# A change to a kernel

A Trainium2 kernel in Tile for eight cores. Each change is traced through the code before it is run; then its result is given, and at the end why.

## The reference

~~~python
import numpy as np
import jax
import jax.numpy as jnp
def _softmax(x, axis=-1):
    return jax.nn.softmax(x, axis=axis)
def _gelu(x):
    return jax.nn.gelu(x, approximate=True)
def _silu(x):
    return jax.nn.silu(x)
def _sigmoid(x):
    return jax.nn.sigmoid(x)
def _layernorm(x, axis=-1, eps=1e-05):
    m = jnp.mean(x, axis=axis, keepdims=True)
    v = jnp.var(x, axis=axis, keepdims=True)
    return (x - m) / jnp.sqrt(v + eps)
def _scatter_add(tgt, idx, src, axis=0):
    return tgt.at[idx].add(src)
def _segment_sum(src, seg, n):
    return jax.ops.segment_sum(src, seg, n)
kernel_name = 'mk_xattn_ffn_d1_seqx_r2_340537'
def setup_float32(seed: int=0):
    np.random.seed(seed)
    _w = jnp.asarray
    def _rec_inputs():
        import jax
        import jax.numpy as jnp
        _rk = jax.random.key(0)
        x = -0.000125 + 0.9999 * jax.random.normal(jax.random.fold_in(_rk, 1), (8, 512, 2048), jnp.float32)
        _lenS = 512 - jax.random.randint(jax.random.fold_in(_rk, 7), (8,), 0, max(1, 512 // 4) + 1, jnp.int32)
        _lenS2 = 512 - jax.random.randint(jax.random.fold_in(_rk, 8), (8,), 0, max(1, 512 // 4) + 1, jnp.int32)
        _ctx_4096P = jax.random.normal(jax.random.fold_in(_rk, 11), (8, 16, 2048), jnp.float32)
        _ctx_4096c = jax.random.dirichlet(jax.random.fold_in(_rk, 511), 0.3 * jnp.ones((16,), jnp.float32), (8, 512))
        _ctx_4096t = jnp.einsum('bsk,bkd->bsd', _ctx_4096c, _ctx_4096P)
        _ctx_4096t = _ctx_4096t * jax.lax.rsqrt(jnp.mean(jnp.square(_ctx_4096t)) + 1e-12) * 0.953939
        ctx_4096 = -1.52775e-05 + 0.999936 * (_ctx_4096t + 0.3 * jax.random.normal(jax.random.fold_in(_rk, 611), (8, 512, 2048), jnp.float32))
        return (x, ctx_4096)
    x, ctx_4096 = _rec_inputs()
    def _L0_xattn_setup():
        import jax, jax.numpy as jnp
        import numpy as np
        H = 8
        C = 2
        def _autocorrelation(Q, K, V):
            B, L, D = Q.shape
            d = D // H
            q = Q.reshape(B, L, H, d).transpose(0, 2, 1, 3)
            k = K.reshape(B, L, H, d).transpose(0, 2, 1, 3)
            v = V.reshape(B, L, H, d).transpose(0, 2, 1, 3)
            qf = jnp.fft.fft(q, axis=2)
            kf = jnp.fft.fft(k, axis=2)
            corr = jnp.fft.ifft(qf * jnp.conj(kf), axis=2).real
            topk = int(C * np.log(L))
            w, idx = jax.lax.top_k(corr.transpose(0, 1, 3, 2), topk)
            w = jax.nn.softmax(w, axis=-1)
            pos = jnp.arange(L)[:, None]
            out = jnp.zeros_like(v)
            for i in range(topk):
                g = jnp.minimum(idx[:, :, None, :, i] + pos, L - 1)
                out = out + w[:, :, None, :, i] * jnp.take_along_axis(v, g, axis=2)
            return out.transpose(0, 2, 1, 3).reshape(B, L, D)
        key = jax.random.key(0)
        k1, k2, k3 = jax.random.split(key, 3)
        B, L, D = (16, 256, 2048)
        Q = jax.random.normal(k1, (B, L, D), dtype=jnp.float32)
        K = jax.random.normal(k2, (B, L, D), dtype=jnp.float32)
        V = jax.random.normal(k3, (B, L, D), dtype=jnp.float32)
        return {'Q': Q, 'K': K, 'V': V}
    _L0_xattn_all = _L0_xattn_setup()
    _L0_xattn_in = {k: v for k, v in _L0_xattn_all.items() if k in ()}
    del _L0_xattn_all
    def _L0_ffn_setup():
        import jax, jax.numpy as jnp
        import numpy as np
        key = jax.random.key(0)
        k = jax.random.split(key, 6)
        x = jax.random.normal(k[0], (4, 1024, 2048), jnp.float32)
        W = jax.random.normal(k[1], (2048, 2048), jnp.float32) * 0.02
        bias = jax.random.normal(k[2], (2048,), jnp.float32) * 0.02
        A = jax.random.normal(k[3], (16, 16, 2048), jnp.float32) * 0.02
        Bf = jax.random.normal(k[4], (16, 2048, 16), jnp.float32) * 0.02
        coeffs = jax.random.uniform(k[5], (16,), jnp.float32)
        scales = jnp.full((16,), 0.5, jnp.float32)
        return {'x': x, 'W': W, 'bias': bias, 'A': A, 'Bf': Bf, 'coeffs': coeffs, 'scales': scales}
    _L0_ffn_all = _L0_ffn_setup()
    _L0_ffn_in = {k: v for k, v in _L0_ffn_all.items() if k in ('W', 'bias', 'A', 'Bf', 'coeffs', 'scales')}
    del _L0_ffn_all
    return {'x': x, 'ctx_4096': ctx_4096, 'L0_ffn_W': _L0_ffn_in['W'], 'L0_ffn_bias': _L0_ffn_in['bias'], 'L0_ffn_A': _L0_ffn_in['A'], 'L0_ffn_Bf': _L0_ffn_in['Bf'], 'L0_ffn_coeffs': _L0_ffn_in['coeffs'], 'L0_ffn_scales': _L0_ffn_in['scales']}
def reference_float32(x, ctx_4096, L0_ffn_W, L0_ffn_bias, L0_ffn_A, L0_ffn_Bf, L0_ffn_coeffs, L0_ffn_scales):
    import jax
    import jax.numpy as jnp
    def _L0_xattn_ref(Q, K, V):
        import jax, jax.numpy as jnp
        import numpy as np
        H = 8
        C = 2
        def _autocorrelation(Q, K, V):
            B, L, D = Q.shape
            d = D // H
            q = Q.reshape(B, L, H, d).transpose(0, 2, 1, 3)
            k = K.reshape(B, L, H, d).transpose(0, 2, 1, 3)
            v = V.reshape(B, L, H, d).transpose(0, 2, 1, 3)
            qf = jnp.fft.fft(q, axis=2)
            kf = jnp.fft.fft(k, axis=2)
            corr = jnp.fft.ifft(qf * jnp.conj(kf), axis=2).real
            topk = int(C * np.log(L))
            w, idx = jax.lax.top_k(corr.transpose(0, 1, 3, 2), topk)
            w = jax.nn.softmax(w, axis=-1)
            pos = jnp.arange(L)[:, None]
            out = jnp.zeros_like(v)
            for i in range(topk):
                g = jnp.minimum(idx[:, :, None, :, i] + pos, L - 1)
                out = out + w[:, :, None, :, i] * jnp.take_along_axis(v, g, axis=2)
            return out.transpose(0, 2, 1, 3).reshape(B, L, D)
        return _autocorrelation(Q, K, V)
    def _L0_ffn_ref(x, W, bias, A, Bf, coeffs, scales):
        import jax, jax.numpy as jnp
        import numpy as np
        out = jnp.einsum('bsd,od->bso', x, W) + bias
        xa = jnp.einsum('bsd,erd->ebsr', x, A)
        w = coeffs * scales
        upd = jnp.einsum('ebsr,eor,e->bso', xa, Bf, w)
        return out + upd
    x = x + _L0_xattn_ref(_layernorm(x, axis=-1), ctx_4096, ctx_4096)
    x = x + _L0_ffn_ref(_layernorm(x, axis=-1), L0_ffn_W, L0_ffn_bias, L0_ffn_A, L0_ffn_Bf, L0_ffn_coeffs, L0_ffn_scales)
    return x
_drawn_inputs = setup_float32
def setup_float32(seed=0):
    import zlib
    import numpy as np
    out = dict(_drawn_inputs(seed))
    spreads = {'L0_ffn_scales': (0.5, 0.6)}
    factors = {'L0_ffn_bias': 4.778, 'L0_ffn_coeffs': 2.712}
    for name, (base, spread) in spreads.items():
        noise = np.random.default_rng([zlib.crc32(name.encode()), seed]).standard_normal(out[name].shape)
        drawn = base * np.exp(spread * noise) if base else spread * noise
        out[name] = jnp.asarray(drawn.astype(out[name].dtype))
    for name, factor in factors.items():
        out[name] = (out[name] * factor).astype(out[name].dtype)
    return out
def setup_inputs():
    return {k: jnp.asarray(v).astype(jnp.bfloat16) for k, v in setup_float32(0).items()}
def reference(**inputs):
    out = reference_float32(**{k: v.astype(jnp.float32) for k, v in inputs.items()})
    return jax.tree.map(lambda v: v.astype(jnp.bfloat16), out)
~~~

## The kernel

This version passes the check below.

~~~python
import numpy as np
import concourse.bass as bass
import concourse.tile as tile
from concourse import mybir
from concourse.libnrt import (
    PhysicalAddress,
    get_dma_mask_from_physical,
    logical_to_physical_core_id,
)
BF = mybir.dt.bfloat16
FH = mybir.dt.float16
F32 = mybir.dt.float32
OP = mybir.AluOpType
ACT = mybir.ActivationFunctionType
ENG = mybir.EngineType
GROUPS = [list(range(8))]
P = 128
CORES = ("core_a", "core_b", "hbm")
def input_shard_spec():
    return {
        "x": (CORES, None, None),
        "ctx_4096": (CORES, None, None),
        "L0_ffn_W": (CORES, None),
        "L0_ffn_Bf": (None, CORES, None),
    }
def _bases():
    s = 1 / np.sqrt(512.0)
    ph = np.arange(256)[:, None] - 255.5
    ks = np.concatenate([[256], np.arange(1, 256)])[None, :]
    kn = 2 * np.arange(256)[None, :] + 1
    FC = s * np.cos(2 * np.pi * ks * ph / 512)
    FC[:, 0] = 0
    FS = s * np.sin(2 * np.pi * ks * ph / 512)
    NC = s * np.cos(2 * np.pi * kn * ph / 1024)
    NS = s * np.sin(2 * np.pi * kn * ph / 1024)
    KC = FC.copy()
    KC[:, 0] = 1 / 1024.0
    KC[0, 0] += 0.25
    KCo = np.zeros((128, 128))
    KCo[0, 0] = -0.25
    Dk = 2 * NC.sum(0)
    KN = NC.copy()
    KN[0] -= Dk / 2
    KNo = np.zeros((128, 256))
    KNo[0] = Dk / 2
    tau = np.concatenate([np.arange(256), 511 - np.arange(256)])[None, :]
    wr = np.where(ks.T == 256, 1.0, 2.0)
    c, sn = np.cos(2 * np.pi * ks.T * tau / 512), np.sin(2 * np.pi * ks.T * tau / 512)
    IC, IS = wr * c, -2 * sn
    GC, GS = 0.5 * wr * c, -sn
    GS[0] = 1.0
    HC = np.cos(2 * np.pi * kn.T * tau / 1024)
    HS = -np.sin(2 * np.pi * kn.T * tau / 1024)
    fold = lambda m: m.reshape(2, 128, -1).transpose(1, 0, 2).reshape(128, -1)
    fwd = np.concatenate([fold(m) for m in (FC, FS, KC, NS, KN, NC)] + [KCo, KNo], 1)
    inv = np.concatenate([fold(m) for m in (IC, IS, GC, GS, HC, HS)], 1)
    eye = np.eye(128)
    eyes = np.concatenate([eye, eye, eye, -eye, eye[::-1]], 1)
    return (a.astype(np.float16) for a in (fwd, inv, eyes))
def kernel(tc, ins, outs):
    nc = tc.nc
    x, ctx = ins["x"], ins["ctx_4096"]
    out = outs[0]
    fwd_np, inv_np, eyes_np = _bases()
    fwd_d = nc.inline_tensor(fwd_np, name="fwd_basis")
    inv_d = nc.inline_tensor(inv_np, name="inv_basis")
    eyes_d = nc.inline_tensor(eyes_np, name="eyes")
    NFW = fwd_np.shape[1]
    land = nc.dram_tensor("land", [4, 2, 8, P, 1024], BF)
    from contextlib import ExitStack
    with ExitStack() as es:
        pool = lambda name, bufs=1, **k: es.enter_context(tc.sbuf_pool(name=name, bufs=bufs, **k))
        const = pool("const")
        keep = pool("keep")
        small = pool("small", 4)
        ps2 = es.enter_context(tc.psum_pool(name="ps2", bufs=2))
        ps1 = es.enter_context(tc.psum_pool(name="ps1", bufs=2))
        xt = keep.tile([P, 4, 2048], BF, name="xt")
        x2 = xt[:].bitcast(FH)
        wall = keep.tile([P, 8, 16, 256], BF, name="wall")
        st2 = keep.tile([P, 4, 4, 6], F32, name="st2")
        mv1 = keep.tile([P, 4, 3], F32, name="mv1")
        fwd = const.tile([P, NFW], FH, name="fwd")
        inv = const.tile([P, 6, 2, 512], FH, name="inv")
        eyes = const.tile([P, 640], FH, name="eyes")
        eyeb = const.tile([P, 2, P], BF, name="eyeb")
        xi = const.tile([P, 2], mybir.dt.int32, name="xi")
        ki = const.tile([P, 2, 4], mybir.dt.int32, name="ki")
        bt = const.tile([P, 2, 256], BF, name="bt")
        mids = ExitStack()
        mid = mids.enter_context(tc.sbuf_pool(name="mid", bufs=1))
        dbl = mids.enter_context(tc.sbuf_pool(name="dbl", bufs=2))
        earlys = ExitStack()
        early = earlys.enter_context(tc.sbuf_pool(name="early", bufs=1))
        nc.gpsimd.iota(xi[:], pattern=[[-P, 2]], base=511, channel_multiplier=-1)
        nc.gpsimd.iota(ki[:], pattern=[[-P * 4, 2], [1, 4]], base=2044, channel_multiplier=-4)
        at = bass.IndirectOffsetOnAxis
        for j in range(2):
            nc.sync.dma_start(out=xt[:, j, :], in_=x[0, j * P : (j + 1) * P, :])
            nc.gpsimd.indirect_dma_start(out=xt[:, 2 + j, :], out_offset=None, in_=x[0], in_offset=at(ap=xi[:, j : j + 1], axis=0))
        nc.scalar.dma_start(out=fwd[:], in_=fwd_d[:, :])
        kts = []
        for c in range(4):
            kt = dbl.tile([P, 4, 512], BF, name="kt")
            for j in range(2):
                nc.scalar.dma_start(out=kt[:, j, :], in_=ctx[0, j * P : (j + 1) * P, c * 512 : (c + 1) * 512])
                nc.gpsimd.indirect_dma_start(
                    out=kt[:, 2 + j, :],
                    out_offset=None,
                    in_=ctx[0].rearrange("r (c f) -> (r c) f", c=4),
                    in_offset=at(ap=ki[:, j, c : c + 1], axis=0),
                )
            kts.append(kt)
        nc.sync.dma_start(out=eyes[:], in_=eyes_d[:, :])
        nc.sync.dma_start(out=inv[:], in_=inv_d[:, :].rearrange("p (m t f) -> p m t f", m=6, t=2))
        wsl = early.tile([P, 2, 2048], BF, name="wsl")
        al = early.tile([P, 2, 2048], BF, name="al")
        bfl = early.tile([P, 2, 256], BF, name="bfl")
        cw = small.tile([P, 2, 2], BF, name="cw")
        wmine = early.tile([P, 16, 256], BF, name="wmine")
        W, A, Bf = ins["L0_ffn_W"], ins["L0_ffn_A"], ins["L0_ffn_Bf"]
        nc.gpsimd.dma_start(out=wsl[:], in_=W[:, :].rearrange("(h p) d -> p h d", p=P))
        nc.gpsimd.dma_start(out=al[:], in_=A[:, :, :].rearrange("e r d -> (e r) d").rearrange("(h p) d -> p h d", p=P))
        for h in range(2):
            nc.sync.dma_start(
                out=bfl[:, h, :].rearrange("p (e r) -> p e r", e=16),
                in_=Bf[:, h * P : (h + 1) * P, :].rearrange("e o r -> o e r"),
            )
            for i, nm in enumerate(("L0_ffn_coeffs", "L0_ffn_scales")):
                src = ins[nm][h * 8 : (h + 1) * 8].unsqueeze(1).unsqueeze(2).to_broadcast([8, 16, 1])
                nc.sync.dma_start(out=cw[:, h, i : i + 1], in_=src)
        nc.vector.tensor_copy(eyeb[:, 0, :], eyes[:, 0:P])
        nc.vector.tensor_copy(eyeb[:, 1, :], eyes[:, 512:640])
        wv = small.tile([P, 2], F32, name="wv")
        nc.vector.tensor_tensor(out=wv[:], in0=cw[:, :, 0], in1=cw[:, :, 1], op=OP.mult)
        for g in range(2):
            pt = ps1.tile([P, 2, P], BF, name="pt", tag="corr")
            for h in range(2):
                nc.tensor.transpose(pt[:, h, :], bfl[:, h, g * P : (g + 1) * P], eyeb[:, 0, :])
            nc.vector.tensor_scalar(out=bt[:, g, :].rearrange("p (h q) -> p h q", h=2), in0=pt[:], scalar1=wv[:, g : g + 1], scalar2=None, op0=OP.mult)
        for j in range(16):
            pw = ps1.tile([P, 256], F32, name="pw", tag="conv")
            ds = slice(j * P, (j + 1) * P)
            for g in range(2):
                nc.tensor.matmul(pw[:], lhsT=al[:, g, ds], rhs=bt[:, g, :], start=(g == 0), stop=False)
            for h in range(2):
                nc.tensor.matmul(pw[:, h * P : (h + 1) * P], lhsT=wsl[:, h, ds], rhs=eyeb[:, 0, :], start=False, stop=(h == 1))
            nc.scalar.copy(wmine[:, j, :], pw[:])
        with tc.collective(replica_groups=GROUPS, shared_outs=[wall[:]], sems=1) as cc:
            inc = cc.remote_dma_broadcast_einops(
                wall[:].rearrange("p r j o -> p r (j o)"),
                wmine[:].rearrange("p j o -> p (j o)"),
                remote_sem=cc.sems[0],
                repeat="R p f -> S p R f",
            )
            cc.wait_inc(cc.sems[0], inc, acquire=[wall[:]])
        eps = const.tile([P, 1], F32, name="eps")
        nc.vector.memset(eps[:], 1e-5)
        def stats_to(mv, st):
            nc.vector.bn_aggr(out=mv[:, 0:2], in_=st)
            nc.scalar.activation(mv[:, 2:3], mv[:, 1:2], ACT.Sqrt, bias=eps[:], scale=1.0)
            nc.vector.reciprocal(mv[:, 2:3], mv[:, 2:3])
        for j in range(4):
            st = small.tile([P, 4, 6], F32, name="st")
            for c in range(4):
                nc.vector.bn_stats(out=st[:, c, :], in_=xt[:, j, c * 512 : (c + 1) * 512])
            stats_to(mv1[:, j], st[:])
        earlys.close()
        lates = ExitStack()
        late = lates.enter_context(tc.sbuf_pool(name="late", bufs=1, reuse_waits="tile"))
        FC, FS, KC, NS, KN, NCW = range(6)
        fb = lambda m, t, f: fwd[:, m * 512 + t * 256 + f * P : m * 512 + t * 256 + (f + 1) * P]
        kco = fwd[:, 3072:3200]
        kno = lambda f: fwd[:, 3200 + f * P : 3200 + (f + 1) * P]
        IC, IS, GC, GS, HC, HS = range(6)
        def dft(dst, m, src, extra=None, extra_src=None):
            ps = ps2.tile([P, 2, 512], F32, name="dftps", tag="a")
            for f in range(2):
                ex = extra(f) if extra else None
                for t in range(2):
                    nc.tensor.matmul(ps[:, f, :], lhsT=fb(m, t, f), rhs=src[:, t, :], start=(t == 0), stop=(t == 1 and ex is None))
                if ex is not None:
                    nc.tensor.matmul(ps[:, f, :], lhsT=ex, rhs=extra_src, start=False, stop=True)
            nc.scalar.copy(dst, ps[:])
        def cmul(dst, ac, as_, bc, bs, n):
            t = late.tile([P, 4, 512], FH, name="cm")[:, 0:n]
            nc.vector.tensor_tensor(out=dst[:, 0], in0=ac, in1=bc, op=OP.mult)
            nc.vector.tensor_tensor(out=t, in0=as_, in1=bs, op=OP.mult)
            nc.vector.tensor_tensor(out=dst[:, 0], in0=dst[:, 0], in1=t, op=OP.add)
            t = late.tile([P, 4, 512], FH, name="cm")[:, 0:n]
            nc.vector.tensor_tensor(out=dst[:, 1], in0=ac, in1=bs, op=OP.mult)
            nc.vector.tensor_tensor(out=t, in0=as_, in1=bc, op=OP.mult)
            nc.vector.tensor_tensor(out=dst[:, 1], in0=dst[:, 1], in1=t, op=OP.subtract)
        for c in range(4):
            cs = slice(c * 512, (c + 1) * 512)
            ke = mid.tile([P, 2, 512], FH, name="ke")
            ko = mid.tile([P, 2, 512], FH, name="ko")
            qe = mid.tile([P, 2, 512], FH, name="qe")
            qo = mid.tile([P, 2, 512], FH, name="qo")
            kt = kts[c]
            xn = mid.tile([P, 4, 512], FH, name="xn")
            for j in range(4):
                nc.vector.tensor_scalar(out=xn[:, j, :], in0=xt[:, j, cs], scalar1=mv1[:, j, 0:1], scalar2=mv1[:, j, 2:3], op0=OP.subtract, op1=OP.mult)
            nc.vector.tensor_tensor(out=ke[:], in0=kt[:, 0:2, :], in1=kt[:, 2:4, :], op=OP.add)
            nc.vector.tensor_tensor(out=ko[:], in0=kt[:, 0:2, :], in1=kt[:, 2:4, :], op=OP.subtract)
            kc = dbl.tile([P, 4, 512], FH, name="kc")
            ks = dbl.tile([P, 4, 512], FH, name="ks")
            dft(kc[:, 0:2], KC, ke, lambda f: kco if f == 0 else None, ko[:, 0, :])
            dft(ks[:, 0:2], FS, ko)
            dft(kc[:, 2:4], KN, ke, kno, ko[:, 0, :])
            dft(ks[:, 2:4], NS, ko)
            nc.vector.tensor_tensor(out=qe[:], in0=xn[:, 0:2, :], in1=xn[:, 2:4, :], op=OP.add)
            nc.vector.tensor_tensor(out=qo[:], in0=xn[:, 0:2, :], in1=xn[:, 2:4, :], op=OP.subtract)
            qc = mid.tile([P, 2, 512], FH, name="qc")
            qs = mid.tile([P, 2, 512], FH, name="qs")
            dft(qc[:], FC, qe)
            dft(qs[:], FS, qo)
            S = dbl.tile([P, 2, 2, 512], FH, name="S")
            cmul(S, qc[:], qs[:], kc[:, 0:2], ks[:, 0:2], 2)
            wf = late.tile([P, 4, 512], FH, name="wf")
            for ct in range(4):
                tsl = slice(ct * P, (ct + 1) * P)
                cp = ps1.tile([P, 512], F32, name="cp", tag="corr")
                for i in range(4):
                    m, f = divmod(i, 2)
                    nc.tensor.matmul(cp[:], lhsT=S[:, m, f, tsl], rhs=inv[:, IC + m, f, :], start=(i == 0), stop=(i == 3))
                m8 = small.tile([P, 8], F32, name="m8")
                n8 = small.tile([P, 8], F32, name="n8")
                nm = small.tile([P, 2], F32, name="nm")
                rest = mid.tile([P, 512], F32, name="rest")
                ex = dbl.tile([P, 512], FH, name="ex")
                wt = dbl.tile([P, 512], FH, name="wt")
                dd = dbl.tile([P, 512], FH, name="dd")
                nc.vector.max(out=m8[:], in_=cp[:])
                nc.vector.tensor_scalar(out=nm[:, 0:1], in0=m8[:, 0:1], scalar1=-1.0, scalar2=None, op0=OP.mult)
                nc.scalar.activation(ex[:], cp[:], ACT.Exp, bias=nm[:, 0:1], scale=1.0)
                nc.vector.match_replace(out=rest[:], in_to_replace=m8[:], in_values=cp[:], imm_value=-3.0e38)
                nc.vector.max(out=n8[:], in_=rest[:])
                nc.vector.scalar_tensor_tensor(out=wt[:], in0=cp[:], scalar=n8[:, 3:4], in1=ex[:], op0=OP.is_ge, op1=OP.mult, accum_out=nm[:, 1:2])
                nc.vector.reciprocal(nm[:, 1:2], nm[:, 1:2])
                nc.gpsimd.tensor_scalar(out=dd[:], in0=eyes[:, 0:512], scalar1=nm[:, 1:2], scalar2=None, op0=OP.mult)
                wp = ps1.tile([P, 4, P], F32, name="wp", tag="corr")
                for t in range(2):
                    o2 = wp[:, 2 * t : 2 * t + 2, :]
                    nc.tensor.matmul(o2, lhsT=wt[:, t * P : (t + 1) * P], rhs=dd[:, 0:256], start=True, stop=False)
                    nc.tensor.matmul(o2, lhsT=wt[:, 256 + t * P : 256 + (t + 1) * P], rhs=dd[:, 256:512], start=False, stop=True)
                nc.scalar.copy(wf[:, :, tsl], wp[:])
            wfr = wf[:].rearrange("p (t e) c -> p e t c", e=2)
            wc = late.tile([P, 4, 512], FH, name="wc")
            ws = late.tile([P, 4, 512], FH, name="ws")
            dft(wc[:, 0:2], FC, wfr[:, 0])
            dft(ws[:, 0:2], FS, wfr[:, 1])
            dft(wc[:, 2:4], NCW, wfr[:, 0])
            dft(ws[:, 2:4], NS, wfr[:, 1])
            pr = late.tile([P, 2, 4, 512], FH, name="pr")
            cmul(pr, kc[:], ks[:], wc[:], ws[:], 4)
            nc.gpsimd.tensor_copy(pr[0:1, 1, 0, :], kc[0:1, 0, :])
            for l in range(4):
                ls = slice(l * P, (l + 1) * P)
                cv = ps1.tile([P, 512], F32, name="cv", tag="conv")
                nc.tensor.matmul(cv[:], lhsT=eyeb[:, 0, :], rhs=xt[:, l, cs], start=True, stop=False)
                for i, (m, q, f) in enumerate((m, q, f) for q in (0, 2) for m in range(2) for f in range(2)):
                    nc.tensor.matmul(cv[:], lhsT=inv[:, GC + q + m, f, ls], rhs=pr[:, m, q + f, :], start=False, stop=(i == 7))
                nc.scalar.copy(x2[:, l, cs], cv[:])
                nc.vector.bn_stats(out=st2[:, l, c, :], in_=cv[:])
        lates.close()
        mids.close()
        work = pool("work", 2, reuse_waits="tile")
        bias = work.tile([P, 2048], BF, name="bias")
        nc.sync.dma_start(out=bias[:], in_=ins["L0_ffn_bias"][:].partition_broadcast(P))
        with tc.collective(replica_groups=GROUPS, shared_outs=[land[:]], sems=8) as cc:
            for l in range(4):
                mv = small.tile([P, 3], F32, name="mv2")
                stats_to(mv, st2[:, l])
                xb = work.tile([P, 2048], BF, name="xb")
                nc.vector.tensor_scalar(out=xb[:], in0=x2[:, l, :], scalar1=mv[:, 0:1], scalar2=mv[:, 2:3], op0=OP.subtract, op1=OP.mult)
                nc.gpsimd.tensor_tensor(out=x2[:, l, :], in0=x2[:, l, :], in1=bias[:], op=OP.add)
                xT = work.tile([P, 16, P], BF, name="xT")
                flip = l // 2
                lo = l if not flip else 5 - l
                for h in range(2):
                    tp = ps2.tile([P, 8, P], F32, name="tp", tag="a")
                    for j in range(8):
                        js = slice((h * 8 + j) * P, (h * 8 + j + 1) * P)
                        nc.tensor.matmul(tp[:, j, :], lhsT=xb[:, js], rhs=eyeb[:, flip, :], start=True, stop=True)
                    nc.scalar.copy(xT[:, h * 8 : h * 8 + 8, :], tp[:])
                for oh in range(2):
                    ob = work.tile([P, 1024], BF, name="ob")
                    for o2 in range(2):
                        oc = oh * 2 + o2
                        fp = ps1.tile([P, 512], F32, name="fp", tag="conv")
                        for j in range(16):
                            nc.tensor.matmul(fp[:].rearrange("p (r o) -> p r o", r=2), lhsT=xT[:, j, :], rhs=wall[:, 2 * oc : 2 * oc + 2, j, :], start=(j == 0), stop=(j == 15 and not flip))
                        res, dst = x2[:, l, oc * 512 : (oc + 1) * 512], ob[:, o2 * 512 : (o2 + 1) * 512]
                        if flip:
                            nc.tensor.matmul(fp[:], lhsT=eyes[:, 512:640], rhs=res, start=False, stop=True)
                            nc.vector.tensor_copy(dst, fp[:])
                        else:
                            nc.vector.tensor_tensor(out=dst, in0=fp[:], in1=res, op=OP.add)
                    sem = cc.sems[l * 2 + oh]
                    for arm in tc.SwitchCoreId([ENG.Pool, ENG.SP], n=128):
                        r = arm.logical % 8
                        base = arm.logical - r
                        phys = lambda q: logical_to_physical_core_id(base + q, arm.node_id_4, trn_type="TRN2")
                        if r == 0:
                            if l == 0 and oh == 0:
                                cc.wait_entry_barrier(synchronizes=[land[:]])
                            tot = sum(bin(get_dma_mask_from_physical(phys(q), arm.pa.phys)).count("1") for q in range(1, 8))
                            nc.sync.dma_start(out=out[0, lo * P : (lo + 1) * P, oh * 1024 : (oh + 1) * 1024], in_=ob[:])
                            cc.wait_inc(sem, tot, acquire=[land[l, oh]])
                            for q in range(1, 8):
                                nc.sync.dma_start(out=out[q, lo * P : (lo + 1) * P, oh * 1024 : (oh + 1) * 1024], in_=land[l, oh, q])
                        else:
                            dp = PhysicalAddress.from_phys(phys(0), node_id=arm.node_id_4)
                            cc.remote_dma(
                                land[l, oh, r],
                                ob[:],
                                remote_sem=sem,
                                pid=dp.pnc,
                                routing_id=dp.rid,
                                dma_engine_mask=get_dma_mask_from_physical(arm.pa.phys, dp.phys),
                            )
~~~

## The check

Each version is built for the chip and then run in the instruction-level simulator with its race detector on. The run must end, and the outputs must be finite and agree with the reference within bounds. A version can fail by a data race, a semaphore race, a deadlock, NaN or inf, wrong values, a read of memory that it has not written, or a refusal by the build. The simulator fills memory that was never written with NaN and refuses most reads of bytes that still belong to an earlier tile. Tile gives a tile its slot at its first write; tiles of one tag take their slots in the order in which the code first writes them, while other ready work may be reordered; a deadlock over slots is found when the kernel is built.

## Change 1, to the kernel above

~~~diff
--- before.py
+++ after.py
@@ -45,12 +45,12 @@
     KNo[0] = Dk / 2
     tau = np.concatenate([np.arange(256), 511 - np.arange(256)])[None, :]
     wr = np.where(ks.T == 256, 1.0, 2.0)
-    c, sn = np.cos(2 * np.pi * ks.T * tau / 512), np.sin(2 * np.pi * ks.T * tau / 512)
-    IC, IS = wr * c, -2 * sn
-    GC, GS = 0.5 * wr * c, -sn
+    IC, IS = wr * np.cos(2 * np.pi * ks.T * tau / 512), -2 * np.sin(2 * np.pi * ks.T * tau / 512)
+    l = np.arange(512)[None, :]
+    GC, GS = 0.5 * wr * np.cos(2 * np.pi * ks.T * l / 512), -np.sin(2 * np.pi * ks.T * l / 512)
     GS[0] = 1.0
-    HC = np.cos(2 * np.pi * kn.T * tau / 1024)
-    HS = -np.sin(2 * np.pi * kn.T * tau / 1024)
+    HC = np.cos(2 * np.pi * kn.T * l / 1024)
+    HS = -np.sin(2 * np.pi * kn.T * l / 1024)
     fold = lambda m: m.reshape(2, 128, -1).transpose(1, 0, 2).reshape(128, -1)
     fwd = np.concatenate([fold(m) for m in (FC, FS, KC, NS, KN, NC)] + [KCo, KNo], 1)
     inv = np.concatenate([fold(m) for m in (IC, IS, GC, GS, HC, HS)], 1)
@@ -60,6 +60,7 @@
 def kernel(tc, ins, outs):
     nc = tc.nc
     x, ctx = ins["x"], ins["ctx_4096"]
+    W, A, Bf = ins["L0_ffn_W"], ins["L0_ffn_A"], ins["L0_ffn_Bf"]
     out = outs[0]
     fwd_np, inv_np, eyes_np = _bases()
     fwd_d = nc.inline_tensor(fwd_np, name="fwd_basis")
@@ -73,101 +74,53 @@
         const = pool("const")
         keep = pool("keep")
         small = pool("small", 4)
-        ps2 = es.enter_context(tc.psum_pool(name="ps2", bufs=2))
-        ps1 = es.enter_context(tc.psum_pool(name="ps1", bufs=2))
+        pss = ExitStack()
+        ps2 = pss.enter_context(tc.psum_pool(name="ps2", bufs=2))
+        ps1 = pss.enter_context(tc.psum_pool(name="ps1", bufs=2))
+        mids = ExitStack()
+        mid = mids.enter_context(tc.sbuf_pool(name="mid", bufs=1))
+        dbl = mids.enter_context(tc.sbuf_pool(name="dbl", bufs=2))
         xt = keep.tile([P, 4, 2048], BF, name="xt")
         x2 = xt[:].bitcast(FH)
-        wall = keep.tile([P, 8, 16, 256], BF, name="wall")
-        st2 = keep.tile([P, 4, 4, 6], F32, name="st2")
-        mv1 = keep.tile([P, 4, 3], F32, name="mv1")
+        wall = keep.tile([P, 8, 16, 256], FH, name="wall")
+        wmine = keep.tile([P, 16, 256], FH, name="wmine")
         fwd = const.tile([P, NFW], FH, name="fwd")
         inv = const.tile([P, 6, 2, 512], FH, name="inv")
         eyes = const.tile([P, 640], FH, name="eyes")
         eyeb = const.tile([P, 2, P], BF, name="eyeb")
+        bt = const.tile([P, 2, 256], FH, name="bt")
+        eps = const.tile([P, 1], F32, name="eps")
         xi = const.tile([P, 2], mybir.dt.int32, name="xi")
         ki = const.tile([P, 2, 4], mybir.dt.int32, name="ki")
-        bt = const.tile([P, 2, 256], BF, name="bt")
-        mids = ExitStack()
-        mid = mids.enter_context(tc.sbuf_pool(name="mid", bufs=1))
-        dbl = mids.enter_context(tc.sbuf_pool(name="dbl", bufs=2))
-        earlys = ExitStack()
-        early = earlys.enter_context(tc.sbuf_pool(name="early", bufs=1))
+        s1 = const.tile([P, 4, 4], F32, name="s1")
+        s2 = const.tile([P, 4, 4], F32, name="s2")
+        mv1 = const.tile([P, 4, 2], F32, name="mv1")
+        rs1 = const.tile([P, 4], F32, name="rs1")
+        nc.gpsimd.iota(ki[:], pattern=[[-P * 4, 2], [1, 4]], base=2044, channel_multiplier=-4)
         nc.gpsimd.iota(xi[:], pattern=[[-P, 2]], base=511, channel_multiplier=-1)
-        nc.gpsimd.iota(ki[:], pattern=[[-P * 4, 2], [1, 4]], base=2044, channel_multiplier=-4)
         at = bass.IndirectOffsetOnAxis
-        for j in range(2):
-            nc.sync.dma_start(out=xt[:, j, :], in_=x[0, j * P : (j + 1) * P, :])
-            nc.gpsimd.indirect_dma_start(out=xt[:, 2 + j, :], out_offset=None, in_=x[0], in_offset=at(ap=xi[:, j : j + 1], axis=0))
-        nc.scalar.dma_start(out=fwd[:], in_=fwd_d[:, :])
-        kts = []
-        for c in range(4):
+        def load_ctx(c):
             kt = dbl.tile([P, 4, 512], BF, name="kt")
             for j in range(2):
-                nc.scalar.dma_start(out=kt[:, j, :], in_=ctx[0, j * P : (j + 1) * P, c * 512 : (c + 1) * 512])
+                nc.sync.dma_start(out=kt[:, j, :], in_=ctx[0, j * P : (j + 1) * P, c * 512 : (c + 1) * 512])
                 nc.gpsimd.indirect_dma_start(
                     out=kt[:, 2 + j, :],
                     out_offset=None,
                     in_=ctx[0].rearrange("r (c f) -> (r c) f", c=4),
                     in_offset=at(ap=ki[:, j, c : c + 1], axis=0),
                 )
-            kts.append(kt)
+            return kt
+        kts = [load_ctx(0)]
+        nc.scalar.dma_start(out=fwd[:], in_=fwd_d[:, :])
+        for j in range(2):
+            nc.sync.dma_start(out=xt[:, j, :], in_=x[0, j * P : (j + 1) * P, :])
+            nc.gpsimd.indirect_dma_start(out=xt[:, 2 + j, :], out_offset=None, in_=x[0], in_offset=at(ap=xi[:, j : j + 1], axis=0))
         nc.sync.dma_start(out=eyes[:], in_=eyes_d[:, :])
-        nc.sync.dma_start(out=inv[:], in_=inv_d[:, :].rearrange("p (m t f) -> p m t f", m=6, t=2))
-        wsl = early.tile([P, 2, 2048], BF, name="wsl")
-        al = early.tile([P, 2, 2048], BF, name="al")
-        bfl = early.tile([P, 2, 256], BF, name="bfl")
-        cw = small.tile([P, 2, 2], BF, name="cw")
-        wmine = early.tile([P, 16, 256], BF, name="wmine")
-        W, A, Bf = ins["L0_ffn_W"], ins["L0_ffn_A"], ins["L0_ffn_Bf"]
-        nc.gpsimd.dma_start(out=wsl[:], in_=W[:, :].rearrange("(h p) d -> p h d", p=P))
-        nc.gpsimd.dma_start(out=al[:], in_=A[:, :, :].rearrange("e r d -> (e r) d").rearrange("(h p) d -> p h d", p=P))
-        for h in range(2):
-            nc.sync.dma_start(
-                out=bfl[:, h, :].rearrange("p (e r) -> p e r", e=16),
-                in_=Bf[:, h * P : (h + 1) * P, :].rearrange("e o r -> o e r"),
-            )
-            for i, nm in enumerate(("L0_ffn_coeffs", "L0_ffn_scales")):
-                src = ins[nm][h * 8 : (h + 1) * 8].unsqueeze(1).unsqueeze(2).to_broadcast([8, 16, 1])
-                nc.sync.dma_start(out=cw[:, h, i : i + 1], in_=src)
+        nc.sync.dma_start(out=inv[:, 0:2], in_=inv_d[:, 0:2048].rearrange("p (m t f) -> p m t f", m=2, t=2))
+        kts.append(load_ctx(1))
+        nc.vector.memset(eps[:], 1e-5)
         nc.vector.tensor_copy(eyeb[:, 0, :], eyes[:, 0:P])
         nc.vector.tensor_copy(eyeb[:, 1, :], eyes[:, 512:640])
-        wv = small.tile([P, 2], F32, name="wv")
-        nc.vector.tensor_tensor(out=wv[:], in0=cw[:, :, 0], in1=cw[:, :, 1], op=OP.mult)
-        for g in range(2):
-            pt = ps1.tile([P, 2, P], BF, name="pt", tag="corr")
-            for h in range(2):
-                nc.tensor.transpose(pt[:, h, :], bfl[:, h, g * P : (g + 1) * P], eyeb[:, 0, :])
-            nc.vector.tensor_scalar(out=bt[:, g, :].rearrange("p (h q) -> p h q", h=2), in0=pt[:], scalar1=wv[:, g : g + 1], scalar2=None, op0=OP.mult)
-        for j in range(16):
-            pw = ps1.tile([P, 256], F32, name="pw", tag="conv")
-            ds = slice(j * P, (j + 1) * P)
-            for g in range(2):
-                nc.tensor.matmul(pw[:], lhsT=al[:, g, ds], rhs=bt[:, g, :], start=(g == 0), stop=False)
-            for h in range(2):
-                nc.tensor.matmul(pw[:, h * P : (h + 1) * P], lhsT=wsl[:, h, ds], rhs=eyeb[:, 0, :], start=False, stop=(h == 1))
-            nc.scalar.copy(wmine[:, j, :], pw[:])
-        with tc.collective(replica_groups=GROUPS, shared_outs=[wall[:]], sems=1) as cc:
-            inc = cc.remote_dma_broadcast_einops(
-                wall[:].rearrange("p r j o -> p r (j o)"),
-                wmine[:].rearrange("p j o -> p (j o)"),
-                remote_sem=cc.sems[0],
-                repeat="R p f -> S p R f",
-            )
-            cc.wait_inc(cc.sems[0], inc, acquire=[wall[:]])
-        eps = const.tile([P, 1], F32, name="eps")
-        nc.vector.memset(eps[:], 1e-5)
-        def stats_to(mv, st):
-            nc.vector.bn_aggr(out=mv[:, 0:2], in_=st)
-            nc.scalar.activation(mv[:, 2:3], mv[:, 1:2], ACT.Sqrt, bias=eps[:], scale=1.0)
-            nc.vector.reciprocal(mv[:, 2:3], mv[:, 2:3])
-        for j in range(4):
-            st = small.tile([P, 4, 6], F32, name="st")
-            for c in range(4):
-                nc.vector.bn_stats(out=st[:, c, :], in_=xt[:, j, c * 512 : (c + 1) * 512])
-            stats_to(mv1[:, j], st[:])
-        earlys.close()
-        lates = ExitStack()
-        late = lates.enter_context(tc.sbuf_pool(name="late", bufs=1, reuse_waits="tile"))
         FC, FS, KC, NS, KN, NCW = range(6)
         fb = lambda m, t, f: fwd[:, m * 512 + t * 256 + f * P : m * 512 + t * 256 + (f + 1) * P]
         kco = fwd[:, 3072:3200]
@@ -182,33 +135,35 @@
                 if ex is not None:
                     nc.tensor.matmul(ps[:, f, :], lhsT=ex, rhs=extra_src, start=False, stop=True)
             nc.scalar.copy(dst, ps[:])
-        def cmul(dst, ac, as_, bc, bs, n):
-            t = late.tile([P, 4, 512], FH, name="cm")[:, 0:n]
-            nc.vector.tensor_tensor(out=dst[:, 0], in0=ac, in1=bc, op=OP.mult)
-            nc.vector.tensor_tensor(out=t, in0=as_, in1=bs, op=OP.mult)
-            nc.vector.tensor_tensor(out=dst[:, 0], in0=dst[:, 0], in1=t, op=OP.add)
-            t = late.tile([P, 4, 512], FH, name="cm")[:, 0:n]
-            nc.vector.tensor_tensor(out=dst[:, 1], in0=ac, in1=bs, op=OP.mult)
-            nc.vector.tensor_tensor(out=t, in0=as_, in1=bc, op=OP.mult)
-            nc.vector.tensor_tensor(out=dst[:, 1], in0=dst[:, 1], in1=t, op=OP.subtract)
-        for c in range(4):
-            cs = slice(c * 512, (c + 1) * 512)
+        def cmul(dst, tmp, ac, as_, bc, bs):
+            tt = nc.vector.tensor_tensor
+            tt(out=dst[:, 0], in0=ac, in1=bc, op=OP.mult)
+            tt(out=tmp, in0=as_, in1=bs, op=OP.mult)
+            tt(out=dst[:, 0], in0=dst[:, 0], in1=tmp, op=OP.add)
+            tt(out=dst[:, 1], in0=ac, in1=bs, op=OP.mult)
+            tt(out=tmp, in0=as_, in1=bc, op=OP.mult)
+            tt(out=dst[:, 1], in0=dst[:, 1], in1=tmp, op=OP.subtract)
+        K, Q = [None] * 4, [None] * 4
+        def stage_k(c):
+            kt = kts[c]
             ke = mid.tile([P, 2, 512], FH, name="ke")
             ko = mid.tile([P, 2, 512], FH, name="ko")
-            qe = mid.tile([P, 2, 512], FH, name="qe")
-            qo = mid.tile([P, 2, 512], FH, name="qo")
-            kt = kts[c]
-            xn = mid.tile([P, 4, 512], FH, name="xn")
-            for j in range(4):
-                nc.vector.tensor_scalar(out=xn[:, j, :], in0=xt[:, j, cs], scalar1=mv1[:, j, 0:1], scalar2=mv1[:, j, 2:3], op0=OP.subtract, op1=OP.mult)
-            nc.vector.tensor_tensor(out=ke[:], in0=kt[:, 0:2, :], in1=kt[:, 2:4, :], op=OP.add)
-            nc.vector.tensor_tensor(out=ko[:], in0=kt[:, 0:2, :], in1=kt[:, 2:4, :], op=OP.subtract)
+            nc.gpsimd.tensor_tensor(out=ke[:], in0=kt[:, 0:2, :], in1=kt[:, 2:4, :], op=OP.add)
+            nc.gpsimd.tensor_tensor(out=ko[:], in0=kt[:, 0:2, :], in1=kt[:, 2:4, :], op=OP.subtract)
             kc = dbl.tile([P, 4, 512], FH, name="kc")
             ks = dbl.tile([P, 4, 512], FH, name="ks")
             dft(kc[:, 0:2], KC, ke, lambda f: kco if f == 0 else None, ko[:, 0, :])
             dft(ks[:, 0:2], FS, ko)
             dft(kc[:, 2:4], KN, ke, kno, ko[:, 0, :])
             dft(ks[:, 2:4], NS, ko)
+            K[c] = kc, ks
+        def stage_q(c):
+            cs = slice(c * 512, (c + 1) * 512)
+            xn = mid.tile([P, 4, 512], FH, name="xn")
+            qe = mid.tile([P, 2, 512], FH, name="qe")
+            qo = mid.tile([P, 2, 512], FH, name="qo")
+            for j in range(4):
+                nc.vector.tensor_scalar(out=xn[:, j, :], in0=xt[:, j, cs], scalar1=mv1[:, j, 0:1], scalar2=rs1[:, j : j + 1], op0=OP.subtract, op1=OP.mult)
             nc.vector.tensor_tensor(out=qe[:], in0=xn[:, 0:2, :], in1=xn[:, 2:4, :], op=OP.add)
             nc.vector.tensor_tensor(out=qo[:], in0=xn[:, 0:2, :], in1=xn[:, 2:4, :], op=OP.subtract)
             qc = mid.tile([P, 2, 512], FH, name="qc")
@@ -216,7 +171,12 @@
             dft(qc[:], FC, qe)
             dft(qs[:], FS, qo)
             S = dbl.tile([P, 2, 2, 512], FH, name="S")
-            cmul(S, qc[:], qs[:], kc[:, 0:2], ks[:, 0:2], 2)
+            kc, ks = K[c]
+            cm = mid.tile([P, 2, 512], FH, name="cq")
+            cmul(S, cm[:], qc[:], qs[:], kc[:, 0:2], ks[:, 0:2])
+            Q[c] = S
+        def stage_b(c):
+            S = Q[c]
             wf = late.tile([P, 4, 512], FH, name="wf")
             for ct in range(4):
                 tsl = slice(ct * P, (ct + 1) * P)
@@ -230,7 +190,7 @@
                 rest = mid.tile([P, 512], F32, name="rest")
                 ex = dbl.tile([P, 512], FH, name="ex")
                 wt = dbl.tile([P, 512], FH, name="wt")
-                dd = dbl.tile([P, 512], FH, name="dd")
+                wn = dbl.tile([P, 512], FH, name="wn")
                 nc.vector.max(out=m8[:], in_=cp[:])
                 nc.vector.tensor_scalar(out=nm[:, 0:1], in0=m8[:, 0:1], scalar1=-1.0, scalar2=None, op0=OP.mult)
                 nc.scalar.activation(ex[:], cp[:], ACT.Exp, bias=nm[:, 0:1], scale=1.0)
@@ -238,13 +198,17 @@
                 nc.vector.max(out=n8[:], in_=rest[:])
                 nc.vector.scalar_tensor_tensor(out=wt[:], in0=cp[:], scalar=n8[:, 3:4], in1=ex[:], op0=OP.is_ge, op1=OP.mult, accum_out=nm[:, 1:2])
                 nc.vector.reciprocal(nm[:, 1:2], nm[:, 1:2])
-                nc.gpsimd.tensor_scalar(out=dd[:], in0=eyes[:, 0:512], scalar1=nm[:, 1:2], scalar2=None, op0=OP.mult)
-                wp = ps1.tile([P, 4, P], F32, name="wp", tag="corr")
+                nc.scalar.mul(wn[:], wt[:], nm[:, 1:2])
+                wp = ps1.tile([P, 4, P], F32, name="wp", tag="conv")
                 for t in range(2):
                     o2 = wp[:, 2 * t : 2 * t + 2, :]
-                    nc.tensor.matmul(o2, lhsT=wt[:, t * P : (t + 1) * P], rhs=dd[:, 0:256], start=True, stop=False)
-                    nc.tensor.matmul(o2, lhsT=wt[:, 256 + t * P : 256 + (t + 1) * P], rhs=dd[:, 256:512], start=False, stop=True)
+                    nc.tensor.matmul(o2, lhsT=wn[:, t * P : (t + 1) * P], rhs=eyes[:, 0:256], start=True, stop=False)
+                    nc.tensor.matmul(o2, lhsT=wn[:, 256 + t * P : 256 + (t + 1) * P], rhs=eyes[:, 256:512], start=False, stop=True)
                 nc.scalar.copy(wf[:, :, tsl], wp[:])
+            return wf
+        def stage_c(c, wf):
+            cs = slice(c * 512, (c + 1) * 512)
+            kc, ks = K[c]
             wfr = wf[:].rearrange("p (t e) c -> p e t c", e=2)
             wc = late.tile([P, 4, 512], FH, name="wc")
             ws = late.tile([P, 4, 512], FH, name="ws")
@@ -253,50 +217,139 @@
             dft(wc[:, 2:4], NCW, wfr[:, 0])
             dft(ws[:, 2:4], NS, wfr[:, 1])
             pr = late.tile([P, 2, 4, 512], FH, name="pr")
-            cmul(pr, kc[:], ks[:], wc[:], ws[:], 4)
+            cm = late.tile([P, 4, 512], FH, name="cm")
+            cmul(pr, cm[:], kc[:], ks[:], wc[:], ws[:])
             nc.gpsimd.tensor_copy(pr[0:1, 1, 0, :], kc[0:1, 0, :])
             for l in range(4):
                 ls = slice(l * P, (l + 1) * P)
+                src = l if l < 2 else 5 - l
                 cv = ps1.tile([P, 512], F32, name="cv", tag="conv")
-                nc.tensor.matmul(cv[:], lhsT=eyeb[:, 0, :], rhs=xt[:, l, cs], start=True, stop=False)
+                nc.tensor.matmul(cv[:], lhsT=eyeb[:, l // 2, :], rhs=xt[:, src, cs], start=True, stop=False)
                 for i, (m, q, f) in enumerate((m, q, f) for q in (0, 2) for m in range(2) for f in range(2)):
                     nc.tensor.matmul(cv[:], lhsT=inv[:, GC + q + m, f, ls], rhs=pr[:, m, q + f, :], start=False, stop=(i == 7))
-                nc.scalar.copy(x2[:, l, cs], cv[:])
-                nc.vector.bn_stats(out=st2[:, l, c, :], in_=cv[:])
+                sq = dbl.tile([P, 512], FH, name="sq")
+                yield nc.scalar.activation(sq[:], cv[:], ACT.Square, accum_out=s2[:, l, c : c + 1]), l, cv
+        def c_out(c, gen):
+            cs = slice(c * 512, (c + 1) * 512)
+            for _, l, cv in gen:
+                nc.scalar.activation(x2o[:, l if l < 2 else 5 - l, cs], cv[:], ACT.Identity, accum_out=s1[:, l, c : c + 1])
+        stage_k(0)
+        for j in range(4):
+            if j < 2:
+                st = small.tile([P, 4, 6], F32, name="st")
+                for c in range(4):
+                    nc.vector.bn_stats(out=st[:, c, :], in_=xt[:, j, c * 512 : (c + 1) * 512])
+                nc.vector.bn_aggr(out=mv1[:, j, :], in_=st[:])
+            else:
+                sm = small.tile([P, 2], F32, name="sm")
+                jk = mid.tile([P, 2048], FH, name="jk")
+                nc.scalar.activation(jk[:], xt[:, j, :], ACT.Square, accum_out=sm[:, 1:2])
+                nc.scalar.activation(jk[:], xt[:, j, :], ACT.Identity, accum_out=sm[:, 0:1])
+                nc.vector.tensor_scalar(out=sm[:], in0=sm[:], scalar1=1 / 2048.0, scalar2=None, op0=OP.mult)
+                nc.vector.tensor_copy(mv1[:, j, 0:1], sm[:, 0:1])
+                nc.vector.tensor_tensor(out=mv1[:, j, 1:2], in0=sm[:, 0:1], in1=sm[:, 0:1], op=OP.mult)
+                nc.vector.tensor_tensor(out=mv1[:, j, 1:2], in0=sm[:, 1:2], in1=mv1[:, j, 1:2], op=OP.subtract)
+        nc.scalar.activation(rs1[:], mv1[:, :, 1], ACT.Sqrt, bias=eps[:], scale=1.0)
+        nc.vector.reciprocal(rs1[:], rs1[:])
+        stage_q(0)
+        earlys = ExitStack()
+        early = earlys.enter_context(tc.sbuf_pool(name="early", bufs=1))
+        wa = early.tile([P, 4, 2048], BF, name="wa")
+        bfl = small.tile([P, 2, 256], BF, name="bfl", bufs=1)
+        cw = small.tile([P, 2, 2], BF, name="cw", bufs=1)
+        wv = small.tile([P, 2], F32, name="wv", bufs=1)
+        wm = small.tile([P, 4], F32, name="wm", bufs=1)
+        nc.sync.dma_start(out=wa[:, 0:2, :], in_=W[:, :].rearrange("(h p) d -> p h d", p=P))
+        nc.sync.dma_start(out=wa[:, 2:4, :], in_=A[:, :, :].rearrange("e r d -> (e r) d").rearrange("(h p) d -> p h d", p=P))
+        for h in range(2):
+            nc.sync.dma_start(
+                out=bfl[:, h, :].rearrange("p (e r) -> p e r", e=16),
+                in_=Bf[:, h * P : (h + 1) * P, :].rearrange("e o r -> o e r"),
+            )
+            for i, nm in enumerate(("L0_ffn_coeffs", "L0_ffn_scales")):
+                src = ins[nm][h * 8 : (h + 1) * 8].unsqueeze(1).unsqueeze(2).to_broadcast([8, 16, 1])
+                nc.sync.dma_start(out=cw[:, h, i : i + 1], in_=src)
+        nc.sync.dma_start(out=inv[:, 2:6], in_=inv_d[:, 2048:6144].rearrange("p (m t f) -> p m t f", m=4, t=2))
+        nc.vector.tensor_tensor(out=wv[:], in0=cw[:, :, 0], in1=cw[:, :, 1], op=OP.mult)
+        wac = wa[:].bitcast(FH)
+        for i in range(4):
+            jk = mid.tile([P, 2048], FH, name="jk")
+            nc.scalar.activation(jk[:], wa[:, i, :], ACT.Identity, accum_out=wm[:, i : i + 1])
+        nc.vector.tensor_scalar(out=wm[:], in0=wm[:], scalar1=1 / 2048.0, scalar2=None, op0=OP.mult)
+        for i in range(4):
+            nc.vector.tensor_scalar(out=wac[:, i, :], in0=wa[:, i, :], scalar1=wm[:, i : i + 1], scalar2=None, op0=OP.subtract)
+        for g in range(2):
+            pt = ps1.tile([P, 2, P], BF, name="pt", tag="corr")
+            for h in range(2):
+                nc.tensor.transpose(pt[:, h, :], bfl[:, h, g * P : (g + 1) * P], eyeb[:, 0, :])
+            nc.vector.tensor_scalar(out=bt[:, g, :].rearrange("p (h q) -> p h q", h=2), in0=pt[:], scalar1=wv[:, g : g + 1], scalar2=None, op0=OP.mult)
+        for j in range(0, 16, 4):
+            pw = ps2.tile([P, 4, 256], F32, name="pw", tag="a")
+            for k in range(4):
+                ds = slice((j + k) * P, (j + k + 1) * P)
+                for g in range(2):
+                    nc.tensor.matmul(pw[:, k, :], lhsT=wac[:, 2 + g, ds], rhs=bt[:, g, :], start=(g == 0), stop=False)
+                for h in range(2):
+                    nc.tensor.matmul(pw[:, k, h * P : (h + 1) * P], lhsT=wac[:, h, ds], rhs=eyes[:, 0:P], start=False, stop=(h == 1))
+            nc.scalar.copy(wmine[:, j : j + 4, :], pw[:])
+        with tc.collective(replica_groups=GROUPS, shared_outs=[wall[:]], sems=1) as cc:
+            inc = cc.remote_dma_broadcast_einops(
+                wall[:].rearrange("p r j o -> p r (j o)"),
+                wmine[:].rearrange("p j o -> p (j o)"),
+                remote_sem=cc.sems[0],
+                repeat="R p f -> S p R f",
+            )
+            cc.wait_inc(cc.sems[0], inc, acquire=[wall[:]])
+        earlys.close()
+        lates = ExitStack()
+        late = lates.enter_context(tc.sbuf_pool(name="late", bufs=1, reuse_waits="tile"))
+        x2o = x2
+        wfs = [None] * 4
+        wfs[0] = stage_b(0)
+        for c in range(4):
+            if c < 3:
+                if c > 0:
+                    kts.append(load_ctx(c + 1))
+                stage_k(c + 1)
+                stage_q(c + 1)
+            c_out(c, stage_c(c, wfs[c]))
+            if c < 3:
+                wfs[c + 1] = stage_b(c + 1)
         lates.close()
         mids.close()
+        pss.close()
         work = pool("work", 2, reuse_waits="tile")
-        bias = work.tile([P, 2048], BF, name="bias")
+        psx = es.enter_context(tc.psum_pool(name="psx", bufs=2, reuse_waits="tile"))
+        psf = es.enter_context(tc.psum_pool(name="psf", bufs=4, reuse_waits="tile"))
+        bias = work.tile([P, 2048], BF, name="bias", bufs=1)
         nc.sync.dma_start(out=bias[:], in_=ins["L0_ffn_bias"][:].partition_broadcast(P))
         with tc.collective(replica_groups=GROUPS, shared_outs=[land[:]], sems=8) as cc:
             for l in range(4):
-                mv = small.tile([P, 3], F32, name="mv2")
-                stats_to(mv, st2[:, l])
-                xb = work.tile([P, 2048], BF, name="xb")
-                nc.vector.tensor_scalar(out=xb[:], in0=x2[:, l, :], scalar1=mv[:, 0:1], scalar2=mv[:, 2:3], op0=OP.subtract, op1=OP.mult)
-                nc.gpsimd.tensor_tensor(out=x2[:, l, :], in0=x2[:, l, :], in1=bias[:], op=OP.add)
-                xT = work.tile([P, 16, P], BF, name="xT")
-                flip = l // 2
-                lo = l if not flip else 5 - l
+                mv = small.tile([P, 4], F32, name="mv2")
+                nc.vector.reduce_sum(mv[:, 0:1], s1[:, l, :], axis=mybir.AxisListType.X)
+                nc.vector.reduce_sum(mv[:, 1:2], s2[:, l, :], axis=mybir.AxisListType.X)
+                nc.vector.tensor_scalar(out=mv[:, 0:2], in0=mv[:, 0:2], scalar1=1 / 2048.0, scalar2=None, op0=OP.mult)
+                nc.vector.tensor_tensor(out=mv[:, 2:3], in0=mv[:, 0:1], in1=mv[:, 0:1], op=OP.mult)
+                nc.vector.tensor_tensor(out=mv[:, 2:3], in0=mv[:, 1:2], in1=mv[:, 2:3], op=OP.subtract)
+                nc.scalar.activation(mv[:, 3:4], mv[:, 2:3], ACT.Sqrt, bias=eps[:], scale=1.0)
+                nc.vector.reciprocal(mv[:, 3:4], mv[:, 3:4])
+                xT = work.tile([P, 16, P], FH, name="xT")
                 for h in range(2):
-                    tp = ps2.tile([P, 8, P], F32, name="tp", tag="a")
+                    tp = psx.tile([P, 8, P], FH, name="tp")
                     for j in range(8):
                         js = slice((h * 8 + j) * P, (h * 8 + j + 1) * P)
-                        nc.tensor.matmul(tp[:, j, :], lhsT=xb[:, js], rhs=eyeb[:, flip, :], start=True, stop=True)
+                        nc.tensor.transpose(tp[:, j, :], x2[:, l if l < 2 else 5 - l, js], eyes[:, 0:P])
                     nc.scalar.copy(xT[:, h * 8 : h * 8 + 8, :], tp[:])
+                xb = work.tile([P, 2048], FH, name="xb")
+                nc.gpsimd.tensor_tensor(out=xb[:], in0=x2[:, l if l < 2 else 5 - l, :], in1=bias[:], op=OP.add)
                 for oh in range(2):
                     ob = work.tile([P, 1024], BF, name="ob")
                     for o2 in range(2):
                         oc = oh * 2 + o2
-                        fp = ps1.tile([P, 512], F32, name="fp", tag="conv")
+                        fp = psf.tile([P, 512], F32, name="fp")
                         for j in range(16):
-                            nc.tensor.matmul(fp[:].rearrange("p (r o) -> p r o", r=2), lhsT=xT[:, j, :], rhs=wall[:, 2 * oc : 2 * oc + 2, j, :], start=(j == 0), stop=(j == 15 and not flip))
-                        res, dst = x2[:, l, oc * 512 : (oc + 1) * 512], ob[:, o2 * 512 : (o2 + 1) * 512]
-                        if flip:
-                            nc.tensor.matmul(fp[:], lhsT=eyes[:, 512:640], rhs=res, start=False, stop=True)
-                            nc.vector.tensor_copy(dst, fp[:])
-                        else:
-                            nc.vector.tensor_tensor(out=dst, in0=fp[:], in1=res, op=OP.add)
+                            nc.tensor.matmul(fp[:].rearrange("p (r o) -> p r o", r=2), lhsT=xT[:, j, :], rhs=wall[:, 2 * oc : 2 * oc + 2, j, :], start=(j == 0), stop=(j == 15))
+                        nc.vector.scalar_tensor_tensor(out=ob[:, o2 * 512 : (o2 + 1) * 512], in0=fp[:], scalar=mv[:, 3:4], in1=xb[:, oc * 512 : (oc + 1) * 512], op0=OP.mult, op1=OP.add)
                     sem = cc.sems[l * 2 + oh]
                     for arm in tc.SwitchCoreId([ENG.Pool, ENG.SP], n=128):
                         r = arm.logical % 8
@@ -306,10 +359,10 @@
                             if l == 0 and oh == 0:
                                 cc.wait_entry_barrier(synchronizes=[land[:]])
                             tot = sum(bin(get_dma_mask_from_physical(phys(q), arm.pa.phys)).count("1") for q in range(1, 8))
-                            nc.sync.dma_start(out=out[0, lo * P : (lo + 1) * P, oh * 1024 : (oh + 1) * 1024], in_=ob[:])
+                            nc.sync.dma_start(out=out[0, l * P : (l + 1) * P, oh * 1024 : (oh + 1) * 1024], in_=ob[:])
                             cc.wait_inc(sem, tot, acquire=[land[l, oh]])
                             for q in range(1, 8):
-                                nc.sync.dma_start(out=out[q, lo * P : (lo + 1) * P, oh * 1024 : (oh + 1) * 1024], in_=land[l, oh, q])
+                                nc.sync.dma_start(out=out[q, l * P : (l + 1) * P, oh * 1024 : (oh + 1) * 1024], in_=land[l, oh, q])
                         else:
                             dp = PhysicalAddress.from_phys(phys(0), node_id=arm.node_id_4)
                             cc.remote_dma(
~~~

### Trace

1. Hunks in order.
- `_bases`: GC, GS, HC, HS use `l` in place of the folded `tau`; IC, IS keep `tau`.
- Setup: the two PSUM pools go under `pss`; `mid`/`dbl` open earlier; `wall`, `wmine`, `bt` become fp16; `wmine` moves to `keep`; `s1`, `s2`, `rs1` are new.
- Loads: `load_ctx(c)` is called on demand over `kt`'s two slots; `inv` arrives in two DMAs.
- `cmul` takes its scratch tile; the chunk loop becomes `stage_k`, `stage_q`, `stage_b`, `stage_c`, `c_out`.
- `stage_b`: `wn` replaces `dd`; `wp` moves from tag `corr` to `conv`.
- `stage_c`: `src = l if l < 2 else 5 - l`; Square and Identity with `accum_out` replace copy and `bn_stats`.
- Statistics and weight preparation move and change; `pw` is four groups in tag `a`.
- Tail: new pools `psx`, `psf`; rows are natural, normalization is a scale after the product.

2. Row order. Slot 2 of `xt` holds rows 511..384, slot 3 rows 383..256. At l=2, src=3 and `eyeb[:, 1, :]` is the reversed identity, so cv partition 0 gets slot 3 partition 127, row 256. At l=3, src=2 gives rows 384..511. The new GC and HC columns at `ls` are natural rows 256.. and 384.., matching. `c_out` writes slot `5 - l`, the slot just read; l=2 does not destroy l=3's source. The tail reads `x2[:, 5-l]` with `s1[:, l]` and stores to `l * P`. All agree.

3. Is `xt` overwritten before a later reader? `c_out(0, ...)` writes columns 0..511; `stage_q(1)`, earlier in code, reads 512..1023, and `stage_q(0)` ran before. The row statistics read all columns before `stage_q(0)`. The write to x2 depends on cv, whose group read those xt bytes. Ordered by data.

4. Slots. `kt`: chunks 0 and 1 fill both; `load_ctx(2)` at c=1 needs `stage_k(0)` done, and `load_ctx(3)` at c=2 needs `stage_k(1)`; both readers precede. The list has indices 2 and 3 by then. `kc`/`ks`: chunk 2 is written at c=1 and takes chunk 0's slot, last read in `stage_c(0)` in the previous trip; chunk 3 waits on `stage_c(1)`. While `stage_c(c)` runs only chunks c and c+1 live. `S(c+1)` coexists with at most `S(c)`, already consumed. `wf` has one slot: `stage_b(1)` follows `stage_c(0)`'s reads. No later tile is needed to free an earlier one, so no cycle appears.

5. Generator order: each `yield` passes Square's result, then Identity reads the same cv before the next cv is made. Both readers are on one engine and cv is not released between. `x2o = x2` is bound before the first call.

6. PSUM. `pw` is 4×256×4 = 4096 bytes, two banks; k=0,1 share one. For k=0: g=0 starts, g=1 adds, h=0 and h=1 add onto their column halves. Only then k=1's start clears the bank's bits; the Trainium skill's PSUM page says data stays. k=0 accumulates no more. In `wp`, t=0 also closes before t=1 starts. Banks: tag `a` 2×2, `corr` 2, `conv` 2, eight in all. Afterwards `tp` is 8×128×2 = 2048 bytes ×2 and `fp` ×4, six banks, opened after `pss.close()`.

7. Operand legality. `tp` is fp16 with fp16 `x2` and `eyes`. The matmuls of `wac` with `bt` and with `eyes` are fp16 pairs; `xt` with `eyeb` is bf16. The final `scalar_tensor_tensor` has one PSUM tensor, `fp`, and `xb` from SBUF. GpSimd's new `ke`, `ko`, `xb` touch SBUF only. `accum_out` targets are fp32. Whether `tile(..., bufs=1)` and an AP multiplier in `nc.scalar.mul` are accepted rests on the builder; the skill does show a per-partition scale for ACTIVATE.

8. In-place centering: `wac` aliases `wa` with equal 2-byte elements, so input and output coincide exactly, without a shifted overlap. The four Identity sums read `wa[:, i]` first, and `wm` depends on them. A fresh `wac` is read only after the subtraction.

9. Algebra of normalization. sum_d (x−m)W equals sum_d x(W−mean W); W rows and A rows both are centered over d, and B's update is linear in A. So x2·wall scaled by `mv[:, 3:4]` is the normalized product; bias and residual come through `xb`. Variance is E[x²]−m² with fp32 sums of 2048 values around unit scale, no harmful cancellation. `s1[:, l, c]` and `s2[:, l, c]` are written for all 16 pairs before the sums. In the first layer, `mv1` columns 0 and 1 are set by `bn_aggr` for j<2 and by the sm path for j≥2; `rs1` covers all four.

10. The weights `wn = wt·(1/sum)` times `[eye, eye]` and `[eye, -eye]` give the same sums as scaled identities did. `cq` is 2×512 as `qc`; `cm` is 4×512.

11. `inv`: columns 0:2048 are m=0,1 (IC, IS), loaded before `stage_b`; 2048:6144 are m=2..5, loaded before `stage_c`.

12. Space per partition. const: 6912+12288+1280+512+1024 plus about 288 = 22304. keep: 16384+65536+8192 = 90112. small: about 2144. mid: seven tiles of 2048, xn 4096, rest 2048, jk 4096 = 24576. dbl: 2×(4×4096+4×1024) = 40960. late: 24576; early 16384 is smaller. Sum 204672 against about 212992. It fits by roughly 8 KiB, though it is larger than before. The tail's work pool is 24576 after mid and late close.

13. Collectives. The broadcast reads `wmine`, now in `keep` and never reused; `wall` is written only by it, and the tail's matmuls follow `acquire=[wall[:]]`. `early` reuse by `late` waits on matmul readers of `wa`. The `land` protocol, semaphores and barrier are unchanged apart from row offsets.

14. Weighing: nothing closed into a fault. The riskiest access is the in-place write of `x2o[:, 5 - l, cs]` over `xt`, closed by `xt[:, src, cs]` using the same slot and by `stage_q(c + 1)` reading other columns. What remains is builder acceptance, chiefly space and the new call forms. The forecast is a pass.

Verdict before the run: it passes the check (chance of passing: 77 in 100).

### Result

The version passed the check.

## Why change 1 passed

A near version produced NaN or inf:

~~~text
concourse.bass_interp.WorkerFailure: Worker process crashed during simulation: 3 (exit code 1), 6 (exit code 1)
Worker 3 raised bass_rust.NonfiniteError: xt_115 has 1 nonfinite elements, 0.0003814697265625%
(The other workers' errors are in this exception's `raised`, and on stderr.)
~~~

From that version to this one:

~~~diff
--- before.py
+++ after.py
@@ -233,5 +233,5 @@
             cs = slice(c * 512, (c + 1) * 512)
             for _, l, cv in gen:
-                nc.scalar.activation(x2o[:, l, cs], cv[:], ACT.Identity, accum_out=s1[:, l, c : c + 1])
+                nc.scalar.activation(x2o[:, l if l < 2 else 5 - l, cs], cv[:], ACT.Identity, accum_out=s1[:, l, c : c + 1])
         stage_k(0)
         for j in range(4):
@@ -339,8 +339,8 @@
                     for j in range(8):
                         js = slice((h * 8 + j) * P, (h * 8 + j + 1) * P)
-                        nc.tensor.transpose(tp[:, j, :], x2[:, l, js], eyes[:, 0:P])
+                        nc.tensor.transpose(tp[:, j, :], x2[:, l if l < 2 else 5 - l, js], eyes[:, 0:P])
                     nc.scalar.copy(xT[:, h * 8 : h * 8 + 8, :], tp[:])
                 xb = work.tile([P, 2048], FH, name="xb")
-                nc.gpsimd.tensor_tensor(out=xb[:], in0=x2[:, l, :], in1=bias[:], op=OP.add)
+                nc.gpsimd.tensor_tensor(out=xb[:], in0=x2[:, l if l < 2 else 5 - l, :], in1=bias[:], op=OP.add)
                 for oh in range(2):
                     ob = work.tile([P, 1024], BF, name="ob")
~~~

The easiest place to break is the fp16 write-back over `xt`. `x2` is `xt[:].bitcast(FH)`, so each write destroys bf16 bytes. In `stage_c`, `src = l if l < 2 else 5 - l` makes l=2 read slot 3 and l=3 read slot 2. This version writes `x2o[:, l if l < 2 else 5 - l, cs]`: each trip overwrites only the slot that its own cv has just read, so l=3 still finds bf16 in slot 2. The tail's transposes and its `xb` add take the same index.

The near version wrote `x2o[:, l, cs]`. At l=2 it put fp16 into slot 2, and at l=3 `xt[:, src, cs]` read those bits as bf16. Dependency tracking orders the pair but cannot make the value right. By the bit patterns, fp16 8.0 is 0x4800, which as bf16 is 131072, above fp16's largest 65504; its Identity write to slot 3 becomes inf.

The message fits: 1 element at 0.00038147% is 1 of 262144, that is 128 × 2048, the width of the `xb` add's read of `x2[:, l, :]`. That this add is the reporting read is likely, since the message names only `xt_115`. The rule comes from the code: a slot stored under another dtype must have no later reader of the old data.

On a chip. No chip run of this version is shown, and a pass in the simulator leaves that open.

The trace in hindsight. Step 2 decided it: "l=2 does not destroy l=3's source" is exactly what the near version gets wrong, and step 3's "those xt bytes" argument supports it for each l. Step 12's 204672 recounts. The pass settles the doubts of steps 7 and 14: the builder accepts `tile(..., bufs=1)`, the per-partition multiplier in `nc.scalar.mul`, and the space. Those had rested on a guess about the builder.

To carry over. When a row permutation moves into the operand reads of a loop that overwrites its source in place under another dtype, list the slot read and the slot written per trip, and check that no later trip reads a slot already overwritten.
